# A change to a kernel

A Trainium2 kernel in raw Bass. Each change is traced through the code before it is run; then its result is given, and at the end why.

## The inputs

From the reference program:

~~~python
kernel_name = 'mk_prb_d1_jaxref_r2_24aaca'
_drawn_inputs = setup_inputs
def setup_inputs(seed: int=0):
    np.random.seed(seed)
    _w = jnp.asarray
    def _L0_attn_setup():
        import jax, jax.numpy as jnp
        import numpy as np
        EMB = 512
        HEADS = 16
        HEAD_DIM = EMB // HEADS
        key = jax.random.key(seed)
        ks = jax.random.split(key, 5)
        B, N = (2, 1024)
        x = jax.random.normal(ks[0], (B, N, EMB), dtype=jnp.float32)
        lim_qkv = 1.0 / np.sqrt(EMB)
        qkv_w = jax.random.uniform(ks[1], (3 * EMB, EMB), minval=-lim_qkv, maxval=lim_qkv, dtype=jnp.float32)
        qkv_b = jax.random.uniform(ks[2], (3 * EMB,), minval=-lim_qkv, maxval=lim_qkv, dtype=jnp.float32)
        proj_w = jax.random.uniform(ks[3], (EMB, EMB), minval=-lim_qkv, maxval=lim_qkv, dtype=jnp.float32)
        proj_b = jax.random.uniform(ks[4], (EMB,), minval=-lim_qkv, maxval=lim_qkv, dtype=jnp.float32)
        return {'x': x, 'qkv_w': qkv_w, 'qkv_b': qkv_b, 'proj_w': proj_w, 'proj_b': proj_b}
    _L0_attn_in = _L0_attn_setup()
    def _L0_ffn_setup():
        import jax, jax.numpy as jnp
        import numpy as np
        TOP_K = 2
        key = jax.random.key(seed)
        ks = jax.random.split(key, 6)
        B, S, D, E = (8, 2048, 512, 8)
        s = 1.0 / np.sqrt(D)
        return {'x': jax.random.normal(ks[0], (B, S, D), dtype=jnp.float32), 'Wr': jax.random.normal(ks[1], (D, E), dtype=jnp.float32) * s, 'br': jnp.zeros((E,), dtype=jnp.float32), 'W1': jax.random.normal(ks[2], (E, D, D), dtype=jnp.float32) * s, 'b1': jnp.zeros((E, D), dtype=jnp.float32), 'W2': jax.random.normal(ks[3], (E, D, D), dtype=jnp.float32) * s, 'b2': jnp.zeros((E, D), dtype=jnp.float32)}
    _L0_ffn_in = _L0_ffn_setup()
    _d = {'L0_attn_x': _L0_attn_in['x'], 'L0_attn_qkv_w': _L0_attn_in['qkv_w'], 'L0_attn_qkv_b': _L0_attn_in['qkv_b'], 'L0_attn_proj_w': _L0_attn_in['proj_w'], 'L0_attn_proj_b': _L0_attn_in['proj_b'], 'L0_ffn_Wr': _L0_ffn_in['Wr'], 'L0_ffn_br': _L0_ffn_in['br'], 'L0_ffn_W1': _L0_ffn_in['W1'], 'L0_ffn_b1': _L0_ffn_in['b1'], 'L0_ffn_W2': _L0_ffn_in['W2'], 'L0_ffn_b2': _L0_ffn_in['b2']}
    _x0 = _d['L0_attn_x']
    _d['L0_attn_x'] = jax.random.normal(jax.random.fold_in(jax.random.key(seed), 1), (4, 2048, 512), dtype=_x0.dtype)
    del _x0
    return _d
def setup_inputs(seed=0):
    import zlib
    import numpy as np
    out = dict(_drawn_inputs(seed))
    spreads = {'L0_ffn_br': (0.0, 0.1), 'L0_ffn_b1': (0.0, 0.1), 'L0_ffn_b2': (0.0, 0.1)}
    factors = {'L0_attn_qkv_w': 3.531, 'L0_attn_qkv_b': 4.175, 'L0_attn_proj_b': 3.037}
    for name, (base, spread) in spreads.items():
        noise = np.random.default_rng([zlib.crc32(name.encode()), seed]).standard_normal(out[name].shape)
        drawn = base * np.exp(spread * noise) if base else spread * noise
        out[name] = jnp.asarray(drawn.astype(out[name].dtype))
    for name, factor in factors.items():
        out[name] = (out[name] * factor).astype(out[name].dtype)
    return out
~~~

## The kernel

This version passes the check below. Parts that the changes do not touch are left out, as marked.

~~~python
import concourse.bass as bass
from concourse import mybir
from contextlib import ExitStack
F32 = mybir.dt.float32
F32R = mybir.dt.float32r
U32 = mybir.dt.uint32
ALU = mybir.AluOpType
ACT = mybir.ActivationFunctionType
AX = mybir.AxisListType
P = 128
B, N, C = 4, 2048, 512
H, D = 16, 32
# ... lines 13 to 16 left out
TOK = 512
NCH = N // TOK
TT = TOK // P
HQ = H // 4
NQ = B * HQ
KT = N // P
def since(base, count):
    return max(base + count, 0) if isinstance(base, int) else base + count
def dense_stage(nc, x, x0, wqkvT, qk_bT, v_b, wr, br, w1, b1T, w2, b2, proj_b, qh_d, ql_d, kh_d, kl_d, v_d, y_d):
    NW = 3 * C
    WP = 2 * C
# ... lines 28 to 30 left out
    with ctx:
        def sb(name, shape, dt):
            return ctx.enter_context(nc.sbuf_tensor(name, shape, dt))
        def sem(name):
            return ctx.enter_context(nc.semaphore(name))
# ... lines 36 to 74 left out
        const_ld, x0_ld, row_ld, zeroed, ident_ok = (sem(n) for n in ("const_ld", "x0_ld", "row_ld", "zeroed", "ident_ok"))
        x0_norm, x0_tr, x0_sbd, x0_sc, x0_step, x0_top = (
            sem(n) for n in ("x0_norm", "x0_tr", "x0_sbd", "x0_sc", "x0_step", "x0_top"))
        stage_ld = [sem(f"stage_ld{i}") for i in range(2)]
        flat_ld = [sem(f"flat_ld{i}") for i in range(3)]
        w_hi_done, w_lo_done = sem("w_hi_done"), sem("w_lo_done")
        x_ld = [sem(f"x_ld{i}") for i in range(TT)]
        ln_step, var_summed, var_ready, rstd_done, ln_done = sem("ln_step"), sem("var_summed"), sem("var_ready"), sem("rstd_done"), sem("ln_done")
        ready = {k: sem(f"{k}_ready") for k in ("qk", "v", "h", "t")}
        t_hi, t_lo = sem("t_hi"), sem("t_lo")
        qk_hi_done, qk_lo_done = sem("qk_hi_done"), sem("qk_lo_done")
        v_done, gelu_done, h_hi_done, h_lo_done, h_used = (
            sem(n) for n in ("v_done", "gelu_done", "h_hi_done", "h_lo_done", "h_used"))
        emptied = {"qk": qk_lo_done, "v": v_done, "h": gelu_done, "t": t_lo}
        o_ready, y_added, y_done = sem("o_ready"), sem("y_added"), sem("y_done")
        qk_st = [sem(f"qk_st{i}") for i in range(2)]
        v_st = [sem(f"v_st{i}") for i in range(2)]
        y_st = [sem(f"y_st{i}") for i in range(2)]
        res_ld = [sem(f"res_ld{i}") for i in range(2)]
        b1_ld, bias_half, bias_done = sem("b1_ld"), sem("bias_half"), sem("bias_done")
# ... lines 95 to 118 left out
        with nc.Block() as block:
            @block.sync
            def _(sp):
# ... lines 122 to 127 left out
                for k in range(NPRE):
                    if k == NPRE - 1:
                        sp.wait_ge(w_lo_done, 2)
                    c, part = divmod(k * WP, NW)
                    left = min(WP, NW - part)
                    sp.dma_start(pre_place[k][:, 0:left], wqkvT[c * P:(c + 1) * P, part:part + left]).then_inc(pre_ld[k], 16)
# ... lines 134 to 207 left out
            def _(pool):
# ... lines 209 to 220 left out
                def turn(b, last):
                    for i in range(NCH):
# ... lines 223 to 230 left out
                        for t in range(TT):
# ... lines 232 to 235 left out
                            pool.tensor_tensor(y_out[:, t % 2, :], y_out[:, t % 2, :], y_bias[:, :], ALU.add).then_inc(y_done, 1)
# ... lines 237 to 241 left out
            def _(act):
# ... lines 243 to 285 left out
            def _(dve):
                dve.wait_ge(x0_ld, 16)
                def combine(rows, cols, stepped, count):
                    r, c = slice(0, rows), slice(0, cols)
                    dve.wait_ge(ln_step, stepped)
                    dve.tensor_tensor(mean[r, c], stats[r, c, 1], stats[r, c, 4], ALU.add).then_inc(ln_step, 1)
                    dve.tensor_tensor(mean_gap[r, c], stats[r, c, 1], stats[r, c, 4], ALU.subtract).then_inc(ln_step, 1)
                    dve.tensor_tensor(var_sum[r, c], stats[r, c, 2], stats[r, c, 5], ALU.add).then_inc(ln_step, 1)
# ... lines 294 to 298 left out
                    dve.tensor_tensor(var_eps[r, c], var_sum[r, c], mean_gap[r, c], ALU.add).then_inc(var_summed, 1)
                    dve.wait_ge(var_summed, count)
                    dve.tensor_scalar(var_eps[r, c], var_eps[r, c], 1.0 / C, EPS, ALU.mult, ALU.add).then_inc(var_ready, 1)
# ... lines 302 to 329 left out
                for k in range(NPRE):
# ... lines 331 to 336 left out
                    if k == 2:
                        dve.wait_ge(x0_sc, 1)
                        dve.wait_ge(const_ld, 80)
                        dve.tensor_tensor(score[:, :], acc[0][0:B, 0:E], br_sb[:, :], ALU.add).then_inc(x0_step, 1)
# ... lines 341 to 344 left out
                def turn(b, last):
                    for i in range(NCH):
                        for m in range(8):
# ... lines 348 to 350 left out
                            dve.scalar_tensor_tensor(out=qk_lo[:, m % 2, :], in0=rot[m % 4][:, :], scalar=qk_bias[:, m:m + 1],
                                                     in1=qk_hi[:, m % 2, :].bitcast(F32), op0=ALU.add,
# ... lines 353 to 367 left out
                        for t in range(TT):
# ... lines 369 to 371 left out
                            dve.tensor_tensor(v_out[:, t % 2, :], rot[t % 4][:, :], v_bias[:, :], ALU.add).then_inc(v_done, 1)
                        if i == 0:
# ... lines 374 to 376 left out
                            dve.tensor_tensor(y_bias[:, :], x_res[:, 0, :], x_res[:, 1, :], ALU.add).then_inc(bias_half, 1)
                            dve.wait_ge(bias_half, b + 1)
                            dve.scalar_tensor_tensor(out=y_bias[:, :], in0=y_bias[:, :], scalar=0.5, in1=p_bias[:, :],
                                                     op0=ALU.mult, op1=ALU.add).then_inc(bias_done, 1)
# ... lines 381 to 387 left out
                        for t in range(TT):
# ... lines 389 to 392 left out
                            dve.tensor_tensor(y_out[:, t % 2, :], acc[t][:, :], x_res[:, t % 2, :], ALU.add).then_inc(y_added, 1)
# ... lines 394 to 398 left out
            def _(pe):
# ... lines 400 to 410 left out
                def split_product(out, pairs, start, stop):
                    for k, ((lh, ll), (rh, rl)) in enumerate(pairs):
# ... lines 413 to 441 left out
                            split_product(rot[u % 4][:, :], [((xnT_hi[:, s, c, rows], xnT_lo[:, s, c, rows]), (wq_hi[:, c, 2 * C:], wq_lo[:, c, 2 * C:]))
                                                             for c in range(CC)], True, True).then_inc(ready["v"], 1)
                            u += 1
                        for j in range(9):
                            if j < 8:
                                if i == 0:
                                    pe.wait_ge(w_lo_done, b * NEXP + NPRE + (j // 4 + 1) * 4)
                                pe.wait_ge(*used_bank(b, i, u, last))
                                e, cols = j // 4, slice(j % 4 * P, (j % 4 + 1) * P)
                                split_product(rot[u % 4][:, :], [((we_hi[:, e, 0, c, cols], we_lo[:, e, 0, c, cols]), (xnT_hi[:, s, c, :], xnT_lo[:, s, c, :]))
                                                                 for c in range(CC)], True, True).then_inc(ready["h"], 1)
                                u += 1
                            if j % 2 and j < 8:
                                if not (last and i == NCH - 1):
                                    pe.wait_ge(*used_bank(b, i, u, last))
                                    transpose_tile(b, i * TT + TT + j // 2, j // 2)
                                u += 1
                            if j > 0:
                                k = j - 1
                                pe.wait_ge(h_hi_done, b * NCH * 8 + i * 8 + k + 1)
                                pe.wait_ge(h_lo_done, b * NCH * 8 + i * 8 + k + 1)
                                for t in range(TT):
                                    if k == 0:
                                        pe.wait_ge(y_added, since(b * NCH * TT, i * TT + t + 1 - TT))
                                    rows = slice(t * P, (t + 1) * P)
                                    op = split_product(acc[t][:, :], [((h_hi[:, k % 2, rows], h_lo[:, k % 2, rows]),
                                                                       (we_hi[:, k // 4, 1, k % 4, :], we_lo[:, k // 4, 1, k % 4, :]))],
                                                       k == 0, k == 7)
                                    if k == 7:
                                        op.then_inc(o_ready, 1)
                                if k < 7:
                                    op.then_inc(h_used, 1)
                turn(0, False)
                with pe.Fori(1, B - 1) as b:
                    turn(b, False)
                turn(B - 1, True)
def attention_stage(nc, qh_d, ql_d, kh_d, kl_d, v_d, inv_d, o_d):
    R = 3 * D
    QC = N // TOK
    UN = 4 * TT * (N // 512)
    NP = KT // 2
    QR = 4 * TOK // P
    SLOTS = 7
    AHEAD = 6
# ... lines 486 to 497 stand in the diff
        def sb(name, shape, dt):
            return ctx.enter_context(nc.sbuf_tensor(name, shape, dt))
        def sem(name):
            return ctx.enter_context(nc.semaphore(name))
        k_x = [sb(f"k_x{i}", [R + 1, 4, N], F32R) for i in range(2)]
        q_x = [sb(f"q_x{i}", [R + 1, 4, TOK], F32R) for i in range(QC)]
        v_sb = [sb(f"v_sb{i}", [P, KT, P], F32) for i in range(2)]
        p_sb = sb("p_sb", [P, SLOTS, 4, TOK], F32)
        p_pair = sb("p_pair", [P, 4, 4, TOK], F32)
        ones = sb("ones", [P, D], F32)
        ident = sb("ident_b", [P, P], F32)
        unit_max = sb("unit_max", [P, 4 * TT, N // 512], F32)
        row_max = sb("row_max", [P, 4 * TT], F32)
        shift = sb("shift", [4 * TT, P], F32R)
        o_raw = sb("o_raw", [P, TOK], F32)
        sum_raw = sb("sum_raw", [P, TOK], F32)
        o_inv = sb("o_inv", [P, TOK], F32)
        sum_t = sb("sum_t", [P, QR], F32)
        inv_t = sb("inv_t", [P, QR], F32)
        st_ps = [ctx.enter_context(nc.psum_tensor(f"st_ps{i}", [P, TOK], F32)) for i in range(SB)]
        mx_ps = [ctx.enter_context(nc.psum_tensor(f"mx_ps{i}", [P, 512], F32)) for i in range(RING)]
        o_ps = ctx.enter_context(nc.psum_tensor("o_ps", [P, TOK], F32))
        k_ld = [sem(f"k_ld{i}") for i in range(2)]
        head_ld = [sem(f"head_ld{i}") for i in range(4)]
        q_ld = [sem(f"q_ld{i}") for i in range(QC)]
        v_ld = [sem(f"v_ld{i}") for i in range(2)]
        shift_ld, o_st = sem("shift_ld"), sem("o_st")
        zeroed, ident_ok, ones_ok = sem("zeroed_b"), sem("ident_ok_b"), sem("ones_ok")
        st_ready, unit_ready, rows_ready = sem("st_ready"), sem("unit_ready"), sem("rows_ready")
        pv_done, sum_done = sem("pv_done"), sem("sum_done")
        exp_done, o_copied, shift_done = sem("exp_done"), sem("o_copied"), sem("shift_done")
        bank_read, max_done, inv_done, o_done = sem("bank_read"), sem("max_done"), sem("inv_done"), sem("o_done")
        pair_done, joined = sem("pair_done"), sem("joined")
        sum_ld, inv_st, inv_ld = sem("sum_ld"), sem("inv_st"), sem("inv_ld")
# ... lines 532 to 541 stand in the diff
        TURNED = [p for p, (_, _, step) in enumerate(FILLS) if step == "T"][0]
        UNIT_PLACE = [p for p, (j, _, step) in enumerate(FILLS) if step == "U" and j >= AHEAD]
        UNIT_PLACE += [p for p, (j, _, step) in enumerate(FILLS) if step == "U" and j < AHEAD]
        def filled(step, j, g, first, last):
            if step == "U":
                return not (last and g + (2 if j >= AHEAD else 1) >= G) and (g > -2 or j >= AHEAD)
            return step == "Z" and not (first and (g < 0 or g == 0 and j + NP in PARTS_AT))
        def reads(g, place, first, last):
            if place < 0:
                return reads(g - 1, place + PLACES, first, last)
            if g < 0 and not first:
                return -sum(step != "T" for _, _, step in FILLS[place + 1:])
            return sum(filled(step, j, n, first, last) for n in range(-2 if first else 0, g + 1)
                       for p, (j, _, step) in enumerate(FILLS) if n < g or p <= place)
        READS = sum(step != "T" for _, _, step in FILLS)
        FIRST_READS = reads(G - 1, PLACES, True, False)
        def read_count(L, g, place, first, last):
            n = reads(g, place, first, last)
            return n if first else (L * G + g + 1) * READS + (n + FIRST_READS - (G + g + 1) * READS)
        PARTS_IN = sum(at < NP for at in PARTS_AT)
        LAST_PART = PARTS_AT[-1]
        PART_PLACE = {at: PLACE[at % NP, STEPS[at % NP].index("Z")] for at in PARTS_AT}
        PARTS_BY = {at: n + 1 for n, at in enumerate(PARTS_AT)}
        ALL_READS = read_count(TURNS - 1, G - 1, PLACES, False, True)
        def part_before(at):
            if at == PARTS_AT[0]:
                return 0
            old = PARTS_AT[PARTS_AT.index(at) - 1]
            return PART_PLACE[old] - (PLACES if at >= NP > old else 0)
        def unit_at(j, i):
            steps = "".join(STEPS[AHEAD if j >= AHEAD else 0:j]) + STEPS[j][:i]
            return steps.count("U") + (0 if j >= AHEAD else FIRST)
        def units_of(j):
            return [unit_at(j, i) for i, step in enumerate(STEPS[j]) if step == "U"]
        def bank(g, m):
            return (g * SK + m) % SB
        def score_read(g, m):
            if m >= SB or g > 0:
                return g * SK + m - SB + 1
            return [n for n in range(-SB, 0) if bank(G, n) == bank(0, m)][0] + 1
        assert units_of(AHEAD - 1)[-1] == UN - 1 and "".join(STEPS).count("U") == UN and TURNED >= RING
        assert all(step.count("S") == 8 for step in STEPS)
        with nc.Block() as block:
            @block.sync
            def _(sp):
                def load_keys(it, u, heads):
                    for part, src in enumerate((kh_d, kh_d, kl_d)):
                        sp.dma_start(k_x[u][part * D:(part + 1) * D, heads, :].bitcast(F32),
# ... lines 590 to 592 left out
                def load_queries(it, qc):
                    for part, src in enumerate((qh_d, ql_d, qh_d)):
                        sp.dma_start(q_x[qc][part * D:(part + 1) * D, :, :].bitcast(F32),
                                     src[it, :, qc * TOK:(qc + 1) * TOK].rearrange("(h d) n -> d h n", d=D)).then_inc(q_ld[qc], 16)
                def load_shift(count, qc):
                    sp.wait_ge(shift_done, count)
                    sp.dma_start(q_x[qc][R:R + 1, :, :].bitcast(F32),
                                 shift[:, :].bitcast(F32)).then_inc(shift_ld, 16)
                def spread_sums(read):
                    sp.wait_ge(bank_read, read)
                    sp.dma_start(sum_t[:, :], sum_raw[0:P:D, :]).then_inc(sum_ld, 16)
                def spread_inverse(count):
                    sp.wait_ge(inv_done, count)
                    sp.dma_start(inv_d.rearrange("h (r n) -> (h r) n", n=QR), inv_t[:, :]).then_inc(inv_st, 16)
                    sp.wait_ge(inv_st, count * 16)
                    if not (isinstance(count, int) and count == 1):
                        sp.wait_ge(o_st, (count - 1) * 16)
                    for h in range(4):
                        sp.dma_start(o_inv[h * D:(h + 1) * D, :], inv_d[h, :].partition_broadcast(D)).then_inc(inv_ld, 16)
                def store_group(turn0, it, qc, count):
                    dst = o_d[it, :, qc * TOK:(qc + 1) * TOK]
                    sp.lower_val(dst.offset * 4)
                    sp.wait_ge(o_done, count)
                    sp.dma_start(dst, o_inv[:, :]).then_inc(o_st, 16)
                load_queries(0, 0)
                for h in range(4):
                    for part, src in enumerate((kh_d, kh_d, kl_d)):
                        sp.dma_start(k_x[0][part * D:(part + 1) * D, h, :].bitcast(F32), src[0, h * D:(h + 1) * D, :]).then_inc(head_ld[h], 16)
                for qc in range(1, QC):
                    load_queries(0, qc)
                load_values(0, 0)
                load_shift(1, 0)
                def turn(L, first, last):
                    for g in range(G):
                        u, qc = g // QC, g % QC
                        it, more = L * 2 + u, not (last and u == 1)
                        if qc == 0 and more:
                            sp.wait_ge(pv_done, L * G * KT + g * KT)
                            load_keys(it + 1, 1 - u, slice(0, 2))
                        if qc > 0 and more:
                            sp.wait_ge(st_ready, L * G * SK + g * SK)
                            if qc < 3:
                                load_keys(it + 1, 1 - u, slice(qc + 1, qc + 2))
                            else:
                                load_values(it + 1, 1 - u)
                            load_queries(it + 1, qc - 1)
                        if qc == 0 and not (first and u == 0):
                            sp.wait_ge(st_ready, L * G * SK + g * SK)
# ... lines 641 to 650 stand in the diff
                    turn(L, False, False)
                turn(TURNS - 1, False, True)
                spread_sums(ALL_READS + len(PARTS_AT) - PARTS_IN)
                spread_inverse(NQ * QC)
                store_group(0, NQ - 1, QC - 1, NQ * QC)
                sp.wait_ge(o_st, NQ * QC * 16)
            @block.gpsimd
            def _(pool):
                pool.memset(ident[:, :], 0.0).then_inc(zeroed, 1)
                pool.wait_ge(zeroed, 1)
                pool.affine_select(out=ident[:, :], in_=ident[:, :], compare_op=ALU.not_equal, fill=1.0, base=0,
                                   pattern=[[-1, P]], channel_multiplier=1).then_inc(ident_ok, 1)
                pool.wait_ge(ident_ok, 1)
                pool.memset(ones[:, :], 1.0).then_inc(ones_ok, 1)
                for i in range(2):
                    pool.wait_ge(ones_ok, i + 1)
                    pool.memset(k_x[i][R:R + 1, :, :].bitcast(F32), 1.0).then_inc(ones_ok, 1)
                pool.wait_ge(ones_ok, 3)
                def normalise(count):
                    pool.wait_ge(inv_ld, count * 64)
                    pool.wait_ge(o_copied, count)
                    pool.tensor_tensor(o_inv[:, :], o_raw[:, :], o_inv[:, :], ALU.mult).then_inc(o_done, 1)
                def pair(at, i, slot):
                    pool.wait_ge(exp_done, at * SK + 8 * i + 8)
                    n = at * KT + 2 * i
                    pool.tensor_tensor(p_pair[:, slot, :, :], p_sb[:, n % SLOTS, :, :], p_sb[:, (n + 1) % SLOTS, :, :],
                                       ALU.add).then_inc(pair_done, 1)
                def join(into, slot):
                    pool.dma_start(p_pair[:, into, :, :], p_pair[:, slot, :, :], accum_op=ALU.add).then_inc(joined, 16)
# ... lines 680 to 717 stand in the diff
                def turn_shift(count):
                    act.wait_ge(rows_ready, count)
                    if not (isinstance(count, int) and count == 1):
                        act.wait_ge(shift_ld, (count - 1) * 16)
                    act.activation(shift[:, :], mx_ps[TURNED % RING][0:4 * TT, 0:P], ACT.Copy, scale=-1.0).then_inc(shift_done, 1)
                def copy_o(count):
                    act.wait_ge(pv_done, count * KT)
                    act.wait_ge(o_done, count - 1)
                    act.activation(o_raw[:, :], o_ps[:, :], ACT.Copy).then_inc(o_copied, 1)
                turn_shift(1)
                def turn(L, first, last):
                    for g in range(G):
                        for kt in range(KT):
                            n = g * KT + kt
                            for h in range(4):
                                m = 4 * kt + h
                                if m == 3 and not (first and g == 0):
                                    copy_o(L * G + g)
                                if m == 8 * AHEAD + 3 and not (last and g == G - 1):
                                    turn_shift(L * G + g + 2)
                                act.wait_ge(st_ready, L * G * SK + 4 * n + h + 1)
                                if h == 0:
                                    act.wait_ge(pv_done, since(L * G * KT, n - SLOTS + 1))
                                    old = n - SLOTS
                                    act.wait_ge(pair_done, since(L * G * NA, old // KT * NA + old % KT // 2 + 1))
                                act.activation(p_sb[:, (L * G * KT + n) % SLOTS, h, :], st_ps[bank(g, m)][:, :], ACT.Exp,
                                               scale=SCALE).then_inc(exp_done, 1)
                turn(0, True, False)
                for L in range(1, TURNS - 1):
                    turn(L, False, False)
                turn(TURNS - 1, False, True)
                copy_o(NQ * QC)
            @block.vector
            def _(dve):
                def unit(base, n):
                    dve.wait_ge(unit_ready, base + n + 1)
                    dve.reduce_max(unit_max[:, n // 4, n % 4:n % 4 + 1], mx_ps[UNIT_PLACE[n] % RING][:, :], AX.X).then_inc(bank_read, 1)
                def rows(count, read):
                    dve.wait_ge(bank_read, read)
                    dve.wait_ge(rows_ready, count - 1)
                    dve.reduce_max(row_max[:, :], unit_max[:, :, :], AX.X).then_inc(max_done, 1)
                def gather(groups, at, place, read):
                    dve.wait_ge(sum_done, groups * NS + PARTS_BY[at])
                    if at == PARTS_AT[0]:
                        if not (isinstance(groups, int) and groups == 0):
                            dve.wait_ge(sum_ld, groups * 16)
                        dve.tensor_copy(sum_raw[:, :], mx_ps[place % RING][:, :]).then_inc(bank_read, 1)
                    else:
                        dve.wait_ge(bank_read, read)
                        dve.tensor_tensor(sum_raw[:, :], mx_ps[place % RING][:, :], sum_raw[:, :], ALU.add).then_inc(bank_read, 1)
                def invert(count):
                    dve.wait_ge(sum_ld, count * 16)
                    if not (isinstance(count, int) and count == 1):
                        dve.wait_ge(inv_st, (count - 1) * 16)
                    dve.reciprocal(inv_t[:, :], sum_t[:, :]).then_inc(inv_done, 1)
                for n in range(UN):
                    unit(0, n)
                rows(1, UN)
                for n in range(FIRST):
                    if n == 0:
                        dve.wait_ge(max_done, 1)
                    unit(UN, n)
                def turn(L, first, last):
                    for g in range(G):
                        for j in range(NP):
                            ahead = 2 if j >= AHEAD else 1
                            units = 0
                            for i, step in enumerate(STEPS[j]):
                                if step == "U":
                                    n, units = unit_at(j, i), units + 1
                                    if not (last and g + ahead >= G):
# ... lines 789 to 795 stand in the diff
                                elif step == "Z" and not (first and g == 0):
                                    gather(L * G + g - 1, j + NP, PLACE[j, i], read_count(L, g, part_before(j + NP), first, last))
                            if j == AHEAD - 1 and not (last and g + ahead >= G):
                                rows(L * G + g + 2, read_count(L, g, PLACE[j, STEPS[j].rindex("U")], first, last))
                turn(0, True, False)
                for L in range(1, TURNS - 1):
                    turn(L, False, False)
                turn(TURNS - 1, False, True)
                for n, at in enumerate(PARTS_AT[PARTS_IN:]):
                    gather(NQ * QC - 1, at, PART_PLACE[at], ALL_READS + n)
                invert(NQ * QC)
            @block.tensor
            def _(pe):
                def emptied(L, g, place, first, last):
                    if place - RING == TURNED:
                        pe.wait_ge(shift_done, L * G + g + 2)
                    elif not (first and reads(g, place - RING, first, last) == 0):
                        pe.wait_ge(bank_read, read_count(L, g, place - RING, first, last))
                def unit(n, u, qc):
                    h, t, kc = n // (4 * TT), n // 4 % TT, n % 4
                    pe.matmul(mx_ps[UNIT_PLACE[n] % RING][:, :], q_x[qc][0:R, h, t * P:(t + 1) * P], k_x[u][0:R, h, kc * 512:(kc + 1) * 512],
                              start=True, stop=True).then_inc(unit_ready, 1)
                def turn_rows(count):
                    pe.wait_ge(max_done, count)
                    pe.transpose(mx_ps[TURNED % RING][0:4 * TT, 0:P], row_max[:, :], ident[:, :]).then_inc(rows_ready, 1)
                def values(L, n, u, kt):
                    pe.wait_ge(exp_done, L * G * SK + 4 * n + 4)
                    for h in range(4):
                        rows = slice(h * D, (h + 1) * D)
# ... lines 825 to 836 stand in the diff
                    op.then_inc(sum_done, 1)
                pe.wait_ge(q_ld[0], 48)
                for n in range(UN):
                    if n % (4 * TT) == 0:
                        pe.wait_ge(head_ld[n // (4 * TT)], 48)
                    emptied(0, -2 if n < FIRST else -1, UNIT_PLACE[n], True, False)
                    unit(n, 0, 0)
                pe.wait_ge(ident_ok, 1)
                pe.wait_ge(ones_ok, 3)
                pe.wait_ge(q_ld[1], 48)
                for j in range(AHEAD, NP):
                    for i, step in enumerate(STEPS[j]):
                        if step == "U":
                            emptied(0, -1, PLACE[j, i], True, False)
                            unit(unit_at(j, i), 0, 1)
                        elif step == "T":
                            emptied(0, -1, TURNED, True, False)
                            turn_rows(1)
                def turn(L, first, last):
                    for g in range(G):
                        u, qc = g // QC, g % QC
                        def next_unit(j, i):
                            n = unit_at(j, i)
                            ahead = 2 if j >= AHEAD else 1
                            nu, nq = (g + ahead) % G // QC, (g + ahead) % QC
                            if last and g + ahead >= G:
                                return
                            if n == 0:
                                pe.wait_ge(q_ld[nq], (L * 2 + (g + ahead) // QC + 1) * 48)
                                if (g + ahead) // QC > 0 or not first:
                                    pe.wait_ge(k_ld[nu], (L + (g + ahead) // G + nu) * 144)
                            emptied(L, g, PLACE[j, i], first, last)
                            unit(n, nu, nq)
                        def scores(m):
                            kt, h = m // 4, m % 4
                            if m == 0:
                                pe.wait_ge(shift_ld, (L * G + g + 1) * 16)
                            pe.wait_ge(exp_done, since(L * G * SK, score_read(g, m)))
                            pe.matmul(st_ps[bank(g, m)][:, :], k_x[u][:, h, kt * P:(kt + 1) * P], q_x[qc][:, h, :],
                                      start=True, stop=True).then_inc(st_ready, 1)
                        def products(j):
                            if j == 0:
                                if not (first and g == 0):
                                    for kt in (KT - 2, KT - 1):
                                        values(L, (g - 1) * KT + kt, (g - 1) % G // QC, kt)
                                return
                            if j == 1:
                                pe.wait_ge(v_ld[u], (L + 1) * 16)
                                if not (first and g == 0):
                                    pe.wait_ge(o_copied, L * G + g)
                            for kt in (2 * j - 2, 2 * j - 1):
                                values(L, g * KT + kt, u, kt)
                        def sum_parts(j, place):
                            mine = j in PARTS_AT
                            if not mine and first and g == 0:
                                return
# ... lines 893 to 899 stand in the diff
                            for i, step in enumerate(STEPS[j]):
                                if step == "U":
                                    next_unit(j, i)
                                elif step == "S":
                                    scores(8 * j + STEPS[j][:i].count("S"))
                                elif step == "V":
                                    products(j)
                                elif step == "Z":
                                    sum_parts(j, PLACE[j, i])
                                elif not (last and g == G - 1):
                                    emptied(L, g, TURNED, first, last)
                                    turn_rows(L * G + g + 2)
                turn(0, True, False)
                for L in range(1, TURNS - 1):
                    turn(L, False, False)
                turn(TURNS - 1, False, True)
                for kt in (KT - 2, KT - 1):
# ... lines 917 to 924 stand in the diff
    with ctx:
        def sb(name, shape, dt):
            return ctx.enter_context(nc.sbuf_tensor(name, shape, dt))
        def sem(name):
            return ctx.enter_context(nc.semaphore(name))
        w_f = sb("w_f", [P, CC, C], F32)
        w_hi = sb("w_hi", [P, CC, C], F32R)
        w_lo = sb("w_lo", [P, CC, C], F32R)
        o_in = sb("o_in", [P, 4, CC, TOK], F32)
        o_hi = sb("o_hi", [P, 2, CC, TOK], F32R)
        o_lo = sb("o_lo", [P, 2, CC, TOK], F32R)
        y_in = sb("y_in", [P, 4, TT, C], F32)
        ps = [ctx.enter_context(nc.psum_tensor(f"ps{i}", [P, 512], F32)) for i in range(8)]
        w_ld = [sem(f"w_ld{c}") for c in range(CC)]
        w_hi_done, w_lo_done = sem("w_hi_done_c"), sem("w_lo_done_c")
        o_ld = [sem(f"o_ld{i}") for i in range(4)]
        y_ld = [sem(f"y_ld{i}") for i in range(4)]
        out_st = [sem(f"out_st{i}") for i in range(4)]
        hi_done, lo_done, prod_done, sum_done = sem("hi_done"), sem("lo_done"), sem("prod_done"), sem("out_added")
        with nc.Block() as block:
            @block.sync
            def _(sp):
                for c in range(CC):
                    sp.dma_start(w_f[:, c, :], proj_wT[c * P:(c + 1) * P, :]).then_inc(w_ld[c], 16)
                def load_o(b, i):
                    sp.dma_start(o_in[:, i, :, :], o_d[bass.ds(b * HQ, HQ), :, i * TOK:(i + 1) * TOK].rearrange("q p n -> p q n")).then_inc(o_ld[i], 16)
                def load_y(b, i):
                    sp.dma_start(y_in[:, i, :, :], y_d[bass.ds(b * N + i * TOK, TOK), :].rearrange("(t p) n -> p t n", p=P)).then_inc(y_ld[i], 16)
                for i in range(NCH):
                    load_o(0, i)
                    load_y(0, i)
                def turn(b, first, last):
                    for i in range(NCH):
                        if not last:
                            sp.wait_ge(lo_done, b * NCH * CC + (i + 1) * CC)
                            load_o(b + 1, i)
                        sp.wait_ge(sum_done, b * NCH * TT + (i + 1) * TT)
                        sp.dma_start(out[bass.ds(b * N + i * TOK, TOK), :].rearrange("(t p) n -> p t n", p=P), y_in[:, i, :, :]).then_inc(out_st[i], 16)
                        if i == 0 and not first:
                            sp.wait_ge(out_st[NCH - 1], b * 16)
                            load_y(b, NCH - 1)
                        elif i > 0 and not last:
                            sp.wait_ge(out_st[i - 1], b * 16 + 16)
                            load_y(b + 1, i - 1)
# ... lines 969 to 975 left out
            def _(act):
# ... lines 977 to 989 left out
            def _(dve):
# ... lines 991 to 1000 left out
                def turn(b, last):
                    for i in range(NCH):
# ... lines 1003 to 1005 left out
                        for t in range(TT):
                            n = i * TT + t
                            dve.wait_ge(prod_done, b * NCH * TT + n + 1)
                            dve.tensor_tensor(y_in[:, i, t, :], ps[n % 8][:, :], y_in[:, i, t, :], ALU.add).then_inc(sum_done, 1)
# ... lines 1010 to 1014 left out
            def _(pe):
                pe.wait_ge(w_lo_done, CC)
                def turn(b):
                    for i in range(NCH):
                        pe.wait_ge(lo_done, b * NCH * CC + (i + 1) * CC)
                        for t in range(TT):
                            n = i * TT + t
                            pe.wait_ge(sum_done, since(b * NCH * TT, n - 7))
# ... lines 1023 to 1031 left out
def block_kernel(nc, x, qkv_wT, qk_bT, v_b, proj_wT, proj_b, wr, br, w1, b1T, w2, b2, out):
    def scratch(name, shape):
        return nc.dram_tensor(name, shape, F32, kind="Internal").ap()
    qh_d, ql_d, kh_d, kl_d, o_d = (scratch(n, (NQ, P, N)) for n in ("q_hi_d", "q_lo_d", "k_hi_d", "k_lo_d", "o_d"))
    v_d = scratch("v_d", (NQ, P, KT, P))
# ... lines 1037 to 1070 left out
~~~

## The check

Each version is built for the chip and then run in the instruction-level simulator with its race detector on. The run must end, and the outputs must be finite and agree with the reference within bounds. A version can fail by a data race, a semaphore race, a deadlock, NaN or inf, wrong values, a read of memory that it has not written, or a refusal by the build. The simulator fills memory that was never written with NaN and refuses most reads of bytes that still belong to an earlier tile.

## Change 1, to the kernel above

~~~diff
--- before.py
+++ after.py
@@ -486,12 +486,9 @@
     SB = 3
     RING = 4
     def pair_slots(group):
-        a, b, c, d = 0, 1, 2, 3
-        for _ in range(group):
-            a, b, c, d = c, b, d, a
-        return a, b, c, d
-    NA, NJ = NP + 1, 4
-    PARTS = [(2, 0, False, 7), (4, 0, True, 10), (0, NA, False, 11)]
+        return (0, 1, 2, 3) if group % 2 == 0 else (0, 3, 2, 1)
+    NA, NJ = NP, 6
+    PARTS = [(3, 0, 7), (6, 1, 11)]
     NS = len(PARTS)
     ctx = ExitStack()
     with ctx:
@@ -532,10 +529,10 @@
         G = 2 * QC
         TURNS = NQ // 2
         SK = 4 * KT
-        STEPS = ["USUSUSUVUSSUSUSUS", "USUSUSUVUSSUSUSUS", "USUSUSUVZUSSUSUSUS", "USUSUSUVZUSSUSUSUS",
-                 "USUSUSUVUSSUSUSUS", "USUSUSUVUSSUSUSUS", "USUSUSUVTUSSUSUSUS", "USUSUSUVZUSSUSUSUS"]
+        STEPS = ["SUSUSVUSSUSUSUSUU", "SUSUSVUSSUSUSUSUU", "SUSUSVUSSUSUSUSUU", "SUSUSVZUSSUSUSUSUU",
+                 "SUSUSVUSSUSUSUSUU", "SUSUSVUSSUSUSUSUU", "SUSUSVTUSSUSUSUSUU", "SUSUSVZUSSUSUSUSUU"]
         FIRST = sum(s.count("U") for s in STEPS[AHEAD:])
-        PARTS_AT = [at for _, _, _, at in PARTS]
+        PARTS_AT = [at for _, _, at in PARTS]
         FILLS = [(j, i, step) for j in range(NP) for i, step in enumerate(STEPS[j]) if step in "UTZ"]
         PLACE = {(j, i): p for p, (j, i, _) in enumerate(FILLS)}
         PLACES = -(-len(FILLS) // RING) * RING
@@ -641,10 +638,11 @@
                             load_queries(it, QC - 1)
                         if not (first and g == 0):
                             spread_sums(read_count(L, g, PART_PLACE[LAST_PART], first, last))
+                        if not (first and g == 0):
+                            spread_inverse(L * G + g)
                         if not (last and g == G - 1):
                             load_shift(L * G + g + 2, (qc + 1) % QC)
                         if not (first and g == 0):
-                            spread_inverse(L * G + g)
                             store_group(L, it - 1 if qc == 0 else it, (qc - 1) % QC, L * G + g)
                 turn(0, True, False)
                 for L in range(1, TURNS - 1):
@@ -680,38 +678,43 @@
                 def group(at):
                     a, b, c, d = pair_slots(at)
                     if at > 0:
-                        pool.wait_ge(joined, at * NJ * 16)
+                        pool.wait_ge(sum_done, at * NS - 1)
                     pair(at, 0, a)
-                    pool.wait_ge(pair_done, at * NA)
+                    if at > 0:
+                        last_join(at - 1)
                     pair(at, 1, b)
                     pool.wait_ge(pair_done, at * NA + 2)
                     join(a, b)
                     if at > 0:
-                        pool.wait_ge(sum_done, at * NS - 1)
+                        pool.wait_ge(joined, at * NJ * 16)
                     pair(at, 2, c)
                     if at > 0:
                         pool.wait_ge(sum_done, at * NS)
                     pair(at, 3, d)
-                    pool.wait_ge(pair_done, at * NA + 3)
+                    pool.wait_ge(pair_done, at * NA + 4)
                     pool.wait_ge(joined, (at * NJ + 1) * 16)
+                    join(c, d)
+                    pair(at, 4, b)
+                    pool.wait_ge(joined, (at * NJ + 2) * 16)
                     join(a, c)
-                    pair(at, 4, b)
-                    pool.wait_ge(pair_done, at * NA + 5)
-                    pool.wait_ge(joined, (at * NJ + 2) * 16)
-                    join(d, b)
-                    pair(at, 5, c)
-                    pool.wait_ge(sum_done, at * NS + 1)
-                    pair(at, 6, a)
+                    pair(at, 5, d)
                     pool.wait_ge(pair_done, at * NA + 6)
                     pool.wait_ge(joined, (at * NJ + 3) * 16)
-                    join(d, c)
+                    join(b, d)
                     if at > 0:
                         normalise(at)
-                    pair(at, 7, b)
-                    pool.wait_ge(pair_done, at * NA + NP)
-                    pool.tensor_tensor(p_pair[:, a, :, :], p_pair[:, a, :, :], p_pair[:, b, :, :], ALU.add).then_inc(pair_done, 1)
+                    pair(at, 6, c)
+                    pool.wait_ge(joined, (at * NJ + 4) * 16)
+                    pair(at, 7, d)
+                    pool.wait_ge(pair_done, at * NA + 8)
+                    join(c, d)
+                def last_join(at):
+                    _, b, c, _ = pair_slots(at)
+                    pool.wait_ge(joined, (at * NJ + 5) * 16)
+                    join(b, c)
                 for at in range(NQ * QC):
                     group(at)
+                last_join(NQ * QC - 1)
                 normalise(NQ * QC)
             @block.scalar
             def _(act):
@@ -789,7 +792,7 @@
                                         if n == 0:
                                             dve.wait_ge(max_done, L * G + g + 2)
                                         unit((L * G + g + ahead) * UN, n)
-                                    if j == AHEAD - 1 and units == 3 and not (first and g == 0):
+                                    if j == AHEAD - 2 and units == 3 and not (first and g == 0):
                                         invert(L * G + g)
                                 elif step == "Z" and j in PARTS_AT:
                                     gather(L * G + g, j, PLACE[j, i], read_count(L, g, part_before(j), first, last))
@@ -825,12 +828,9 @@
                         op = pe.matmul(o_ps[rows, :], v_sb[u][:, kt, rows], p_sb[:, (L * G * KT + n) % SLOTS, h, :], start=(kt == 0), stop=(kt == KT - 1))
                     op.then_inc(pv_done, 1)
                 def sums(L, g, i, place):
-                    joins, adds, in_d, at = PARTS[i]
-                    slot = pair_slots(L * G + g)[3 if in_d else 0]
-                    if joins:
-                        pe.wait_ge(joined, ((L * G + g) * NJ + joins) * 16)
-                    else:
-                        pe.wait_ge(pair_done, (L * G + g) * NA + adds)
+                    joins, part, at = PARTS[i]
+                    slot = pair_slots(L * G + g)[part]
+                    pe.wait_ge(joined, ((L * G + g) * NJ + joins) * 16)
                     for h in range(4):
                         op = pe.matmul(mx_ps[place % RING][h * D:(h + 1) * D, :], ones[:, :], p_pair[:, slot, h, :],
                                        start=True, stop=True)
@@ -893,7 +893,7 @@
                             emptied(L, g, place, first, last)
                             if last and (g == G - 1 or g == G - 2 and j > AHEAD):
                                 pe.wait_ge(shift_done, L * G + G)
-                            for i, (_, _, _, at) in enumerate(PARTS):
+                            for i, (_, _, at) in enumerate(PARTS):
                                 if at == (j if mine else j + NP):
                                     sums(L, g if mine else g - 1, i, place)
                         for j in range(NP):
@@ -917,8 +917,8 @@
                     values(TURNS - 1, (G - 1) * KT + kt, 1, kt)
                 pe.wait_ge(bank_read, ALL_READS)
                 for i in range(NS):
-                    if PARTS[i][3] >= NP:
-                        sums(TURNS - 1, G - 1, i, PART_PLACE[PARTS[i][3]])
+                    if PARTS[i][2] >= NP:
+                        sums(TURNS - 1, G - 1, i, PART_PLACE[PARTS[i][2]])
 def output_stage(nc, proj_wT, o_d, y_d, out):
     NC2 = B * NCH
     ctx = ExitStack()
~~~

### Trace

1. The diff, hunk by hunk.
- `pair_slots`: b and d swap every group; a = 0 and c = 2 stay. `NA` goes 9 to 8, `NJ` 4 to 6, and `PARTS` has two entries (joins, part, at), so `NS` = 2.
- `STEPS`, `PARTS_AT`: new order of S, U, V, Z, T; touches the `mx_ps` ring places and `bank_read` counts.
- sync: `spread_inverse` now precedes `load_shift`.
- gpsimd `group`: new pairs, six DMA joins, `last_join` issued inside the next group. Touches `p_pair` slots 0 to 3, `pair_done`, `joined`, `sum_done`.
- vector: `invert` moves to `j == AHEAD - 2`, that is j = 4.
- tensor: `sums` waits on `joined` only; three further lines use the shorter tuples.

2. Do the strings keep the asserted counts? "SUSUSVUSSUSUSUSUU" has S at 0, 2, 4, 7, 8, 10, 12, 14 (eight) and U at 1, 3, 6, 9, 11, 13, 15, 16 (eight). Eight strings give 64 = `UN`. `FIRST` = 16, so the last unit of j = 5 is 16 + 47 = 63. `FILLS` has 64 + 2 + 1 = 67 entries and `PLACES` rounds to 68. Place 67 has no fill. Place 3 looks back at -1, which becomes place 67 of g - 1, and `reads` counts all 66 reads there, a valid bound. The asserts hold.

3. Are the parts counted right? `PARTS_AT` = [7, 11]; Z stands at j = 7 and at j = 3. `PARTS_IN` = 1. `filled` excludes Z at j = 3 for the first g = 0, and `gather` and `sum_parts` skip it too. `part_before(11)` gives `PART_PLACE[7] - PLACES`, the previous group's place. The tail does one sum at 11, and `spread_sums(ALL_READS + 2 - 1)` matches one extra read. These agree.

4. Can the sync reorder hang? In iteration g, `spread_sums` needs the gather at j = 3. `spread_inverse(g)` needs `inv_done` g, from `invert(g)` at j = 4, which waits `sum_ld` g, supplied by the `spread_sums` just issued. `load_shift(g + 2)` then needs `shift_done`, produced around j = 6. Its consumer is `scores(0)` of g + 1. `spread_inverse` also waits `o_st` (g - 1)*16, whose store was issued an iteration earlier. No cycle appears.

5. Does V after three S still match the scalar engine? At j = 0, scores m = 0, 1, 2 precede `products(0)`, which finishes kt 14 and 15 of the former group; the scalar engine's `copy_o` at m = 3 needs exactly that. At j = 6, T follows three S and `turn_shift` sits at m = 51. That closes.

6. The arithmetic of one even group (a, b, c, d = 0, 1, 2, 3). Slot 0 takes p0, join 1 adds p1. Slot 2 takes p2, slot 3 takes p3, join 2 makes slot 2 = p2 + p3, join 3 adds that to slot 0. Part 0 waits for 3 joins and reads slot 0. Slot 1 takes p4, slot 3 takes p5, join 4 sums them in slot 1. Slot 2 takes p6, slot 3 takes p7, join 5 sums them in slot 2, and `last_join` (join 6) adds slot 2 to slot 1. Part 1 waits for 6 joins and reads slot 1. The values are complete if each wait means what it says.

7. Slot reuse inside the group. `pair(at, 4, b)` follows `joined` +1, after join 1 read b. `pair(at, 5, d)` follows +2, `pair(at, 6, c)` follows +3, `pair(at, 7, d)` follows +4. Pair 0 of the next group waits `sum_done` at*2 - 1, so part 0 of the former group has been read. Pair 1 writes the former d, whose reader is join 5; `last_join` waits +5 first. Pair 3 writes the former b and waits `sum_done` at*2. These all have an owner.

8. Deadlock through `sum_done` at*2 before pair 3? Part 1 of the former group runs at Z of j = 3 and needs join 6, issued before pair 1. Scores before that Z reach m = 26, and the exps they need touch kt up to 6, whose `pair_done` demand is old = -1, giving at*8, already reached by pair 7. The exp of kt 13 is the first to need pair 3. No cycle.

9. Does each `joined` wait name one DMA's completion? Joins 1 to 5 are serial: each later join follows a wait on the one before. The boundary differs. For at = 1:
- `last_join(0)` waits `joined` 80, then issues join 6 of group 0 (80 to 96).
- `pair(1, 1, b)` waits `exp_done` 64 + 16 = 80, then `pool.wait_ge(pair_done, at * NA + 2)` waits 10.
- `join(a, b)` issues join 1 of group 1, also `.then_inc(joined, 16)`.
- Only after that comes `pool.wait_ge(joined, at * NJ * 16)`, that is 96.

10. Is join 6 known complete before join 1 of the next group is issued? `pair_done` 10 counts pool adds only. `exp_done` 80 needs scores up to m = 15 of group 1. Those depend on `shift_ld` 2, loaded before group 1, and on earlier exps. The tensor engine waits for join 6 of group 0 only at Z of j = 3, later in its queue. `pair(1, 1, b)` touches slot 3 and nothing of join 6. No wait orders the two, so both can be in flight on one semaphore.

11. Could DMA order close this? Both are issued from gpsimd, but the Trainium skill's DMA page says a DMA's increment of 16 comes from up to 16 engines finishing independently, and that two DMAs in flight sharing one semaphore can let a wait pass before the earlier has landed. With joined at 80, ten increments of join 6 and six of join 1 make 96. The same queue is no substitute.

12. What rests on that 96? `pair(1, 2, c)` overwrites slot 2, which join 6 still reads as its source. The tensor engine's `pe.wait_ge(joined, ((L * G + g) * NJ + joins) * 16)` for part 1 of group 0 is also 96, and guards reading slot 1, which join 6 writes. Both waits can be met by different increments. The old `group` waited `joined` at*NJ before any new join, and that wait is what moved. It repeats for every later group; the final `last_join` has no follower.

13. Other new operands: `p_pair` slots stay within four, and joins keep the gpsimd accumulate form, which the skill requires of SWDGE. `NA` = 8 matches the exp wait `old // KT * NA`.

14. Weighing: strings, counts, slots and the sync order hold. The fault met first is the `joined` wait at 96 with two unordered increments of 16 able to meet it, from group 1 onward. A data race on slots 2 and 1 follows from the same place, but the ambiguity of the wait comes before it. A semaphore race is forecast; the remaining doubt is whether the detector treats two gpsimd DMAs as ordered.

Verdict before the run: it fails with a semaphore race (chance of passing: 14 in 100).

### Result

The version failed with a semaphore race.

~~~text
SemaphoreRace: Pool (I-11097) waits for semaphore $184 joined >= 96, which can be met by Pool (I-11091) (incremented it to 96) and also by Pool (I-11095) (incremented it to 112): on hardware the wait may pass after either.
~~~

## Trying a fix

Steps 9 and 10 found this fault: the two increments named, to 96 and to 112, belong to `last_join(0)` and group 1's `join(a, b)`. The repair can order `joined` at 96 before that second join is issued; moving the existing wait keeps pair 1 overlapped with the last join.

~~~diff
--- before.py
+++ after.py
@@ -685,7 +685,7 @@
                     pair(at, 1, b)
                     pool.wait_ge(pair_done, at * NA + 2)
-                    join(a, b)
                     if at > 0:
                         pool.wait_ge(joined, at * NJ * 16)
+                    join(a, b)
                     pair(at, 2, c)
                     if at > 0:
~~~

Every join now follows a wait for its predecessor's full count, so the increments of group 1's first join are ordered after those counted to 96. The tensor engine's equal wait is closed too. Join 6 depends on join 5 alone, so the earlier wait adds no cycle, and it still guards slot 2 before pair 2. What remains is a second fault in the new step order or the vector and sync moves; their counts recount consistently. Chance of passing: 86 in 100.

The patched version passed the check.

The run confirms that the order of the two joins was the fault (the patched version was not run on a chip). The patch cures it by moving one printed wait. It gives up the overlap of `last_join` with the next `join(a, b)` and keeps the one with `pair(at, 1, b)`. "Join 6 depends on join 5 alone" is false: in Pool's order it also follows `pair(at, 0, a)` and its waits. No other place needs mending.

## Why change 1 failed

The deciding rule is the one behind the message: on a semaphore raised by DMAs, an increment that a wait did not count is safe only if it is ordered after the wait or after the increments that the wait counted, and join 1 of the next group was ordered after neither. The DMA skill page supports it. A chip could be harmed: `pair(at, 2, c)` may overwrite slot 2 while join 6 reads it. Before the change, the `joined` wait for `at * NJ * 16` stood at the top of each group after the first, ahead of any new join.

The trace in hindsight. Step 8 is off by one: `score_read` asks for 24 exps of the group at m = 26, which end at kt 5, not kt 6; its conclusion does not change. Steps 9, 10 and 11 decided the case and hold. The message settles the doubt left in step 14: the detector does not treat these two gpsimd DMAs as ordered.

Step 12 also named the tensor engine's wait for 96, and step 14 a data race on slots 2 and 1; the message names neither. In the patched version, the same moved wait covers both: join 1 of the next group is issued only after join 6 has landed. The failing run ended at the race and left the absence of a deadlock in steps 4 and 8 open; the patched version keeps the new step order and the sync reorder, and it ran to its end. No step rested on left-out lines.

To carry over. When a change moves a DMA's issue or a wait on its semaphore, check every wait for at least a count on that semaphore: each increment that the wait does not count must be ordered after the wait, or after the increments that the wait counts. Otherwise the wait can be met by either.
